# A change to a kernel

A Trainium2 kernel in raw Bass. Each change is traced through the code before it is run; then its result is given, and at the end why.

## The inputs

From the reference program:

~~~python
kernel_name = 'mk_seq_preln_d1_jaxref_r8_f879c2'
~~~

The reference program's inputs, by name, type and shape:

~~~text
L0_attn_x: float32 [8, 512, 128]
L0_attn_w_qkv: float32 [384, 128]
L0_attn_w_proj: float32 [128, 128]
L0_attn_q_norm_w: float32 [8]
L0_attn_k_norm_w: float32 [8]
L0_ffn_signatures_raw: float32 [64, 128]
L0_ffn_knot_values: float32 [8]
L0_ffn_temperature: float32 [1]
L0_ffn_compress_w1: float32 [128, 32]
L0_ffn_compress_b1: float32 [32]
L0_ffn_compress_w2: float32 [32, 2]
L0_ffn_compress_b2: float32 [2]
L0_ffn_spline_w1: float32 [64, 2, 16]
L0_ffn_spline_b1: float32 [64, 16]
L0_ffn_spline_w2: float32 [64, 16, 1]
L0_ffn_spline_b2: float32 [64, 1]
L0_ffn_directions: float32 [64, 128]
L0_ffn_norm_gamma: float32 [128]
L0_ffn_norm_beta: float32 [128]
L0_ffn_output_scale: float32 [1]
~~~

## The kernel

This version passes the check below. Parts that the changes do not touch are left out, as marked.

~~~python
from contextlib import ExitStack
import numpy as np
import concourse.bass as bass
from concourse import mybir
F32 = mybir.dt.float32
BF16 = mybir.dt.bfloat16
ALU = mybir.AluOpType
ACT = mybir.ActivationFunctionType
AX = mybir.AxisListType
P = 128
B, T, D = 8, 512, 128
H, HD = 16, 8
TT = T // P
NT = B * TT
NQ = H // 4
NP = 3
ROWS = 6 * HD
SROWS = ROWS + NP
Q_PARTS = (0, 0, 0, 1, 1, 2)
K_PARTS = (0, 1, 2, 0, 1, 0)
SLOTS = 5
SW = 1024
VW = 32
NTILE, TPC, NCL = 64, 8, 8
GRID, COMP, KNOTS = 16, 32, 8
NSC = NCL + NTILE + COMP
NG = TT * NCL
LINKS = 23
TABW = 4 * GRID + 1 + D
EPS_LN, EPS_RMS = 1e-5, 1e-6
SCALE = HD ** -0.5
THETA = 32.0
BIG = 3.0e38
MASKED = -1.0e30
SAFE = 70.0
GROUPS = ((0, 4), (4, 6), (6, 7), (7, 8))
CHUNKS = ((0, 2), (2, 4), (4, 6), (6, 7), (7, 8))
C_ID = 0
C_MASK = C_ID + P
C_COS = C_MASK + P
C_SIN = C_COS + TT * HD
C_STEP = C_SIN + TT * HD
C_J = C_STEP + KNOTS
C_PREF = C_J + KNOTS
C_EPS = C_PREF + 8
NCONST = C_EPS + 2
V_QW = 0
V_KW = V_QW + HD
V_KNOT = V_KW + HD
V_TEMP = V_KNOT + KNOTS
# ... lines 51 to 53 left out
V_GAM = V_B2 + 2
V_BET = V_GAM + D
V_OS = V_BET + D
NVEC = V_OS + 1
# ... lines 58 to 64 left out
def build(nc, x_d, wqkv_d, wproj_d, sig_d, cw1_d, tab_d, vec_d, const_d, out_d):
    with ExitStack() as ctx:
        def sb(name, shape, dt=F32):
            return ctx.enter_context(nc.sbuf_tensor(name, shape, dt))
        def psum(name, shape):
            return ctx.enter_context(nc.psum_tensor(name, shape, F32))
        def sem(name):
            return ctx.enter_context(nc.semaphore(name))
# ... lines 73 to 77 left out
        vec = sb("vec", [P, NVEC])
# ... lines 79 to 136 left out
        mvc = sb("mvc", [P, NT, 2])
        lnrc = sb("lnrc", [P, 6, NT])
# ... lines 139 to 142 left out
        scratch = nc.dram_tensor("stacks", [B, 2, H, 6, HD, T], BF16, kind="Internal").ap()
        (const_in, w_in, x0_in, x1_in, xr_in, out_done, scr_done,
# ... lines 145 to 148 left out
         s_ready, exp_done, masks_ready, v_moved, v_ready, pv_done, o_copied, ot_done, rec_done, on_done,
         op_done, onT_done, pr_done, x1_done,
         stat2, mv2, ln2, r02, nw2, xf1_ready, xf_stored, xt_done, xfT_done, sc_done, sc_copied,
         beyond_ready, smax_ready, smax_read, nmax_step, nmax_ready, shift_ps, shift_ready, shift_in,
         prep_dve, end_step, scaled, weighted, mag_ready, y_ready, ex_done, gate_step, u7_ready, line_step, line_ready, sel_ready, hot_ready, hot_done,
         hotT_ready, got_done, got_copied, hid_ready, gelu_done, prod_ready, comp_ready, tanh_done,
         stat3, mv3, ln3, r03, nw3, yn_ready, ygb_ready, out_ready) = [sem(n) for n in (
            "const_in w_in x0_in x1_in xr_in out_done scr_done "
            "wsc_ready rope_ready zeros_ready "
            "stat1 mv1 ln1 r01 nw1 xn_ready t1_done xnT_done z_done z_copied sq_done "
            "ss_done lnq rq0 nwq rq_done zn_done rope_a rope_b qkr_done "
            "kt_done p1_done rest_done p2_done parts_done "
            "s_ready exp_done masks_ready v_moved v_ready pv_done o_copied ot_done rec_done on_done "
            "op_done onT_done pr_done x1_done "
            "stat2 mv2 ln2 r02 nw2 xf1_ready xf_stored xt_done xfT_done sc_done sc_copied "
            "beyond_ready smax_ready smax_read nmax_step nmax_ready shift_ps shift_ready shift_in "
            "prep_dve end_step scaled weighted mag_ready y_ready ex_done gate_step u7_ready line_step line_ready sel_ready hot_ready hot_done "
            "hotT_ready got_done got_copied hid_ready gelu_done prod_ready comp_ready tanh_done "
            "stat3 mv3 ln3 r03 nw3 yn_ready ygb_ready out_ready").split()]
        stack_in = [sem(f"stack_in{j}") for j in range(NQ)]
        hidf = hid[:, :, :, :].rearrange("p b t n -> p (b t) n")
        gotf = got[:, :, :, :].rearrange("p b t n -> p (b t) n")
        prod0 = zn[:, :, :].rearrange("p t (a n) -> p (t a) n", n=COMP)
        prod1 = qkr[:, :, :, :].rearrange("p t k (a n) -> p (t k a) n", n=COMP)
        m01 = rest[:, :, :].rearrange("p a (t n) -> p a t n", n=GRID)
        xsf = xs[:, :, :, :].rearrange("p b t d -> p (b t) d")
        xff = xf[:, :, :, :].rearrange("p b t d -> p (b t) d")
# ... lines 176 to 184 left out
        def over_batches(eng, body):
            for b in range(2):
                body(b)
            with eng.Fori(2, B - 3) as b:
                body(b)
            for b in range(B - 3, B):
                body(b)
        def either(eng, main):
# ... lines 193 to 196 left out
            with eng.Else():
                main(False)
        def tiles_of(batches):
            return slice(batches[0] * TT, batches[1] * TT)
        def place(b):
            return b if isinstance(b, int) else 2
        def later(i, n):
            return i >= n if isinstance(i, int) else True
        @block.sync
        def _(sp):
            sp.dma_start(const[:, :], const_d).then_inc(const_in, 16)
            sp.dma_start(xs[:, 0], x_d[0].rearrange("(t p) d -> p t d", p=P)).then_inc(x0_in, 16)
            sp.dma_start(vec[:, :], vec_d.broadcast_to([P, NVEC])).then_inc(w_in, 16)
            sp.dma_start(wqkv[:, :], wqkv_d).then_inc(w_in, 16)
            sp.dma_start(xs[:, 1], x_d[1].rearrange("(t p) d -> p t d", p=P)).then_inc(x1_in, 16)
            sp.dma_start(sig[:, :], sig_d).then_inc(w_in, 16)
            sp.dma_start(wproj[:, :], wproj_d).then_inc(w_in, 16)
            sp.dma_start(wsc[:, NCL + NTILE:NSC], cw1_d).then_inc(w_in, 16)
            sp.dma_start(tab[0:NTILE, :], tab_d).then_inc(w_in, 16)
            sp.dma_start(tab[NTILE:P, :], tab_d).then_inc(w_in, 16)
            for i in range(2, B):
                sp.dma_start(xs[:, i], x_d[i].rearrange("(t p) d -> p t d", p=P)).then_inc(xr_in, 16)
            def store_parts(i):
                for qk, rows in enumerate((Q_PARTS, K_PARTS)):
                    sp.wait_ge(parts_done, i * 2 + (qk + 1))
                    for r in range(6):
                        sp.dma_start(scratch[i, qk, :, r], parts[:, qk, rows[r], :]).then_inc(scr_done, 16)
            def load_stack(i, j):
                if later(i, 1):
                    sp.wait_ge(s_ready, (i - 1) * (NQ * SLOTS) + (j + 1) * SLOTS)
                for qk, st in ((0, stq), (1, stk)):
                    for hh in range(2):
# ... lines 229 to 232 left out
            def load_stacks(i):
                sp.wait_ge(scr_done, (i + 1) * (12 * 16))
                for j in range(NQ):
                    load_stack(i, j)
            store_parts(0)
            sp.wait_ge(zeros_ready, 2)
            load_stacks(0)
            store_parts(1)
            def body(b):
                k = place(b)
                if k < B - 1:
                    load_stacks(b + 1)
                if k < B - 2:
                    store_parts(b + 2)
            over_batches(sp, body)
            for k, (lo, hi) in enumerate(CHUNKS):
                sp.wait_ge(out_ready, k + 1)
                for i in range(lo, hi):
                    sp.dma_start(out_d[i].rearrange("(t p) d -> p t d", p=P), xs[:, i]).then_inc(out_done, 16)
            sp.wait_ge(out_done, B * 16)
        @block.tensor
        def _(pe):
            def transposes(dst, srcs):
                for t, s in enumerate(srcs):
                    ins = nc.tensor.transpose(dst[:, t * P:(t + 1) * P], s, ident)
                return ins
# ... lines 259 to 272 left out
            def qk_transposed(i, qk):
                if qk == 0:
                    pe.wait_ge(qkr_done, i + 1)
                    pe.wait_ge(z_copied, (i + 1 if later(i, 1) else 2) * TT)
                    if later(i, 4):
                        pe.wait_ge(got_copied, 2 * i - 6)
# ... lines 279 to 341 left out
            def quad_transposed(b, j, free, value):
                n = b * NQ + j
                pe.wait_ge(o_copied, n + 1)
                if free is not None:
                    pe.wait_ge(free, value)
                transposes(psC, [oT[:, j % 2, t * P:(t + 1) * P] for t in range(TT)]).then_inc(ot_done, 1)
            def heads_transposed(i):
                pe.wait_ge(on_done, (i + 1) * NQ)
                transposes(psC, [on[:, t, :] for t in range(TT)]).then_inc(op_done, 1)
            def output_projection(i):
                pe.wait_ge(onT_done, i + 1)
                for t in range(TT):
                    ins = nc.tensor.matmul(psC[:, t * D:(t + 1) * D], turned[:, t * P:(t + 1) * P], wproj[:, :],
                                           start=True, stop=True)
                ins.then_inc(pr_done, 1)
            def router_transposed(i, free, value):
                pe.wait_ge(xf1_ready, i + 1)
                pe.wait_ge(free, value)
                transposes(psC, [xf1[:, t, :] for t in range(TT)]).then_inc(xt_done, 1)
            def router_scores(i):
                pe.wait_ge(xfT_done, i + 1)
                for t in range(TT):
                    ins = nc.tensor.matmul(psC[:, t * NSC:(t + 1) * NSC], turned[:, t * P:(t + 1) * P], wsc[:, :],
                                           start=True, stop=True)
                ins.then_inc(sc_done, 1)
            def hot_transposed(i):
                pe.wait_ge(hot_ready, i + 1)
                if isinstance(i, int) and i >= B - 4:
                    pe.wait_ge(rest_done, 2 * B)
                else:
                    pe.wait_ge(z_copied, (i + 5) * TT)
                if later(i, 1):
                    pe.wait_ge(got_copied, 2 * i)
                transposes(psA, [hot[:, 2 * u:2 * u + 2, :].rearrange("p t n -> p (t n)") for u in range(2)])\
                    .then_inc(hot_done, 1)
            def gather(i, a):
                if a == 0:
                    pe.wait_ge(hotT_ready, i + 1)
                else:
                    pe.wait_ge(got_copied, 2 * i + 1)
                half = slice(NTILE * a, NTILE * (a + 1))
                for u in range(2):
                    ins = nc.tensor.matmul(psA[:, u * 256:u * 256 + TABW], hotT[half, u * P:(u + 1) * P], tab[half, :],
                                           start=True, stop=True)
                ins.then_inc(got_done, 1)
            def body(b, exact):
                k = place(b)
                for s in range(NQ * SLOTS):
                    j = s // SLOTS
                    bb, jj = (b, j + 1) if j < NQ - 1 else (b + 1, 0)
                    if j < NQ - 1 or k < B - 1:
                        if exact and s % SLOTS == 0:
                            maxima(bb, jj)
                        scores(bb, jj, s % SLOTS)
                    if s % SLOTS > 0:
                        attend(b, j, (0, 2, 1, 3)[s % SLOTS - 1])
                    if k < B - 2:
                        if s == 1:
                            norm_transposed(b + 2)
                        if s in (3, 5, 7, 9):
                            project(b + 2, (s - 3) // 2)
                        if s == 17:
                            qk_transposed(b + 2, 0)
                        if s == 19:
                            qk_transposed(b + 2, 1)
                    if k >= 2:
                        if s == 11:
                            hot_transposed(b - 2)
                        if s in (13, 15):
                            gather(b - 2, (s - 13) // 2)
                    if k >= 1:
                        if s == 1:
                            quad_transposed(b - 1, 3, on_done, b * NQ - 1)
                        if s == 3:
                            heads_transposed(b - 1)
                        if s == 5:
                            output_projection(b - 1)
                        if s == 10:
                            router_transposed(b - 1, on_done, b * NQ + 1)
                        if s == 12:
                            router_scores(b - 1)
                    if s == 7:
                        quad_transposed(b, 0, x1_done if k >= 1 else None, b)
                    if s == 14:
                        if k >= 1:
                            quad_transposed(b, 1, sc_copied, b)
                        else:
                            quad_transposed(b, 1, on_done, 1)
                    if s == 17:
                        quad_transposed(b, 2, on_done, b * NQ + 2)
            def last_ones():
                i = B - 1
                quad_transposed(i, 3, on_done, B * NQ - 1)
                heads_transposed(i)
                output_projection(i)
                hot_transposed(i - 1)
                gather(i - 1, 0)
                router_transposed(i, x1_done, B)
                gather(i - 1, 1)
                router_scores(i)
                hot_transposed(i)
                gather(i, 0)
                gather(i, 1)
            pe.wait_ge(const_in, 16)
            pe.wait_ge(w_in, 7 * 16)
            for i in range(2):
# ... lines 448 to 465 left out
        def _(act):
            def exp_tables():
                nc.scalar.preload_act_table_set("natural_log_exp_and_others")
            exp_tables()
            def rsqrt_start(out, tmp, in_, scale, eps, log_sem, done_sem, i):
                nc.scalar.activation(tmp, in_, ACT.Ln, bias=eps, scale=scale).then_inc(log_sem, 1)
                act.wait_ge(log_sem, i + 1)
                nc.scalar.activation(out, tmp, ACT.Exp, scale=-0.5).then_inc(done_sem, 1)
            def norm1(i):
                act.wait_ge(mv1, i + 1)
                rsqrt_start(lnr[:, 1, :], lnr[:, 0, :], mv[:, :, 1], 1.0, eps_ln, ln1, r01, i)
            def norm2(i):
                act.wait_ge(mv2, i + 1)
                rsqrt_start(lnrb[:, 1, :], lnrb[:, 0, :], mvb[:, :, 1], 1.0, eps_ln, ln2, r02, i)
            def norm_heads(i):
                act.wait_ge(ss_done, 2 * i + 2)
                rsqrt_start(rr[:, 1, :], rr[:, 5, :], rr[:, 0, :], 1.0 / HD, eps_rms, lnq, rq0, i)
# ... lines 483 to 496 left out
            def copy_heads(i):
                act.wait_ge(op_done, i + 1)
                nc.scalar.activation(turned[:, :], psC[:, :], ACT.Copy).then_inc(onT_done, 1)
            def copy_router(i):
                act.wait_ge(xt_done, i + 1)
                nc.scalar.activation(turned[:, :], psC[:, :], ACT.Copy).then_inc(xfT_done, 1)
            def gate_exp(i, r):
                if r == 0:
                    act.wait_ge(sc_copied, i + 1)
                    if later(i, 1):
                        act.wait_ge(u7_ready, 2 * i)
                    nc.scalar.activation(ex[:, :].rearrange("p (t c) -> p t c", c=NCL), sc[:, :, 0:NCL], ACT.Exp,
                                         scale=nrt[:, 0:1]).then_inc(ex_done, 1)
                else:
                    act.wait_ge(sel_ready, i + 1)
                    nc.scalar.activation(ex[:, :], sel[:, :], ACT.Exp, scale=nrt[:, 0:1]).then_inc(ex_done, 1)
            def copy_hot(i):
                act.wait_ge(hot_done, i + 1)
                nc.scalar.activation(hotT[:, :], psA[:, 0:2 * P], ACT.Copy).then_inc(hotT_ready, 1)
            def copy_got(i, a):
                act.wait_ge(got_done, 2 * i + (a + 1))
                src = psA[:, :].rearrange("p (t n) -> p t n", t=2)
                nc.scalar.activation(got[:, i, a:TT:2, :], src[:, :, 0:TABW], ACT.Copy).then_inc(got_copied, 1)
            def gelu(g):
                c = tiles_of(GROUPS[g])
                act.wait_ge(hid_ready, GROUPS[g][1])
                nc.scalar.activation(hidf[:, c, :], hidf[:, c, :], ACT.Gelu).then_inc(gelu_done, 1)
            def tanh(g):
                c = tiles_of(GROUPS[g])
                act.wait_ge(comp_ready, g + 1)
                nc.scalar.activation(comp[:, :, c], comp[:, :, c], ACT.Tanh).then_inc(tanh_done, 1)
            def last_norm(k):
                c = tiles_of(CHUNKS[k])
                act.wait_ge(mv3, k + 1)
                rsqrt_start(lnrc[:, 1, c], lnrc[:, 0, c], mvc[:, c, 1], 1.0, eps_ln, ln3, r03, k)
            def load_shift(b, j):
# ... lines 533 to 538 left out
            def body(b, exact):
                k = place(b)
                for s in range(NQ * SLOTS):
                    j = s // SLOTS
                    bb, jj = (b, j + 1) if j < NQ - 1 else (b + 1, 0)
                    if j < NQ - 1 or k < B - 1:
                        if exact and s % SLOTS == 0:
                            load_shift(bb, jj)
                        exponentials(bb, jj, s % SLOTS)
                    if k < B - 2:
                        if s in (3, 5, 7, 9):
                            copy_projected(b + 2, (s - 3) // 2)
                        if s == 11:
                            norm_heads(b + 2)
                    if k < B - 3 and s == 8:
                        norm1(b + 3)
                    if k >= 2:
                        if s == 12:
                            copy_hot(b - 2)
                        if s in (13, 15):
                            copy_got(b - 2, (s - 13) // 2)
                    if k >= 1:
                        if s == 4:
                            copy_heads(b - 1)
                        if s == 7:
                            norm2(b - 1)
                        if s == 11:
                            copy_router(b - 1)
                        if s == 14 and k < B - 1:
                            gate_exp(b - 1, 0)
                        if s == 19 and k < B - 1:
                            gate_exp(b - 1, 1)
                    if (k, s) == (B - 2, 0):
                        gelu(0)
                        exp_tables()
                    if (k, s) == (B - 2, 18):
                        tanh(0)
                        gelu(1)
                        exp_tables()
                    if (k, s) == (B - 1, 9):
                        last_norm(0)
                    if (k, s) == (B - 1, 14):
                        tanh(1)
                        gelu(2)
                        exp_tables()
                        last_norm(1)
            def last_ones():
                i = B - 1
                gate_exp(i - 1, 0)
                copy_heads(i)
                gate_exp(i - 1, 1)
                norm2(i)
                copy_hot(i - 1)
                copy_got(i - 1, 0)
                copy_router(i)
                copy_got(i - 1, 1)
                last_norm(2)
                gate_exp(i, 0)
                gelu(3)
                nc.scalar.preload_act_table_set("exp_and_others")
                gate_exp(i, 1)
                tanh(2)
                tanh(3)
                exp_tables()
                copy_hot(i)
                copy_got(i, 0)
                copy_got(i, 1)
                last_norm(3)
                last_norm(4)
            act.wait_ge(const_in, 16)
            norm1(0)
            for t in range(TT):
                copy_projected(0, t)
            norm1(1)
# ... lines 613 to 626 left out
        def _(dve):
            ncv = nc.vector
            def prepare():
# ... lines 630 to 632 left out
                def link(ins):
                    n[0] += 1
                    ins.then_inc(prep_dve, 1)
                    dve.wait_ge(prep_dve, n[0])
# ... lines 637 to 646 left out
                link(ncv.tensor_scalar(sg[:, 0, 0:NCL], csum[:, 0], 0.0, None, ALU.is_lt))
                ncv.tensor_tensor(wsc[:, 0:NCL], csum[:, 1], sg[:, 0, 0:NCL], ALU.subtract).then_inc(wsc_ready, 1)
                link(ncv.tensor_scalar(nrt[:, 0:1], vec[:, V_TEMP:V_TEMP + 1], 1e-6, None, ALU.add))
                link(ncv.reciprocal(nrt[:, 1:2], nrt[:, 0:1]))
# ... lines 651 to 675 left out
            def carry():
                ncv.memset(gap[:, :], 0.0)
# ... lines 678 to 686 left out
            def refine(v_in, scale, eps, r, buf, nw, i):
                ncv.tensor_scalar(buf[:, 2, :], v_in, scale, eps, ALU.mult, ALU.add)
                ncv.tensor_tensor(buf[:, 3, :], r, r, ALU.mult).then_inc(nw, 1)
                dve.wait_ge(nw, 3 * i + 1)
                ncv.scalar_tensor_tensor(buf[:, 2, :], buf[:, 2, :], -0.5, buf[:, 3, :], ALU.mult, ALU.mult)\
                   .then_inc(nw, 1)
                dve.wait_ge(nw, 3 * i + 2)
                return ncv.scalar_tensor_tensor(buf[:, 4, :], buf[:, 2, :], 1.5, r, ALU.add, ALU.mult)\
                    .then_inc(nw, 1)
            def norm1_stats(i):
                if isinstance(i, int) and i < 2:
                    dve.wait_ge((x0_in, x1_in)[i], 16)
                else:
                    dve.wait_ge(xr_in, 16 * (B - 2))
                stats(xs[:, i], st6, mv, stat1, mv1, i)
            def norm1(i):
                dve.wait_ge(r01, i + 1)
                refine(mv[:, :, 1], 1.0, EPS_LN, lnr[:, 1, :], lnr, nw1, i)
                dve.wait_ge(nw1, 3 * i + 3)
                if later(i, 1):
                    dve.wait_ge(t1_done, i)
                for t in range(TT):
                    ins = ncv.tensor_scalar(xn[:, t, :], xs[:, i, t, :], mv[:, t, 0:1], lnr[:, 4, t:t + 1],
                                            ALU.subtract, ALU.mult)
                ins.then_inc(xn_ready, 1)
            def copy_norm(i):
                dve.wait_ge(t1_done, i + 1)
                if later(i, 1):
                    dve.wait_ge(z_done, i * TT)
                ncv.tensor_copy(xnT[:, :], psA[:, :]).then_inc(xnT_done, 1)
# ... lines 717 to 746 left out
            def rotate_sum(i):
                dve.wait_ge(rope_a, i + 1)
                dve.wait_ge(rope_b, i + 1)
                ncv.tensor_tensor(q4, q4, b4, ALU.add).then_inc(qkr_done, 1)
            def split(i, qk):
                dve.wait_ge(kt_done, 2 * i + (qk + 1))
                if qk == 0 and later(i, 1):
                    dve.wait_ge(scr_done, 12 * 16 * i)
                    dve.wait_ge(parts_done, 2 * i)
                ncv.tensor_copy(parts[:, qk, 0, :], psA[:, :]).then_inc(p1_done, 1)
                dve.wait_ge(p1_done, 2 * i + (qk + 1))
                ncv.tensor_tensor(rest[:, qk, :], psA[:, :], parts[:, qk, 0, :], ALU.subtract).then_inc(rest_done, 1)
                dve.wait_ge(rest_done, 2 * i + (qk + 1))
                ncv.tensor_copy(parts[:, qk, 1, :], rest[:, qk, :]).then_inc(p2_done, 1)
# ... lines 761 to 787 left out
            def copy_quad(b, j):
                n = b * NQ + j
                dve.wait_ge(pv_done, n + 1)
                if later(n, 2):
                    dve.wait_ge(ot_done, n - 1)
                ncv.tensor_copy(oT[:, j % 2, :], psO[:, j % 2, :]).then_inc(o_copied, 1)
            def normalise(b, j):
                n = b * NQ + j
                dve.wait_ge(ot_done, n + 1)
                o = psC[:, :].rearrange("p (t c w) -> p t c w", t=TT, w=VW)
                ncv.reciprocal(rec[:, :, :], o[:, :, :, HD]).then_inc(rec_done, 1)
                dve.wait_ge(rec_done, n + 1)
                if j == 0 and later(b, 1):
                    dve.wait_ge(op_done, b)
                ncv.tensor_tensor(on[:, :, 32 * j:32 * j + 32].rearrange("p t (c d) -> p t c d", d=HD),
                                  o[:, :, :, 0:HD], rec[:, :, :].unsqueeze(3).broadcast_to([P, TT, 4, HD]),
                                  ALU.mult).then_inc(on_done, 1)
            def residual(i):
                dve.wait_ge(pr_done, i + 1)
                ncv.tensor_tensor(xs[:, i], psC[:, :].rearrange("p (t d) -> p t d", t=TT), xs[:, i], ALU.add)\
                   .then_inc(x1_done, 1)
            def norm2_stats(i):
                dve.wait_ge(x1_done, i + 1)
                carry()
                stats(xs[:, i], st6b, mvb, stat2, mv2, i)
            def norm2(i):
                dve.wait_ge(r02, i + 1)
                refine(mvb[:, :, 1], 1.0, EPS_LN, lnrb[:, 1, :], lnrb, nw2, i)
                dve.wait_ge(nw2, 3 * i + 3)
                if later(i, 1):
                    dve.wait_ge(xt_done, i)
                    dve.wait_ge(xf_stored, i)
                for t in range(TT):
                    ins = ncv.tensor_scalar(xf1[:, t, :], xs[:, i, t, :], mvb[:, t, 0:1], lnrb[:, 4, t:t + 1],
                                            ALU.subtract, ALU.mult)
                ins.then_inc(xf1_ready, 1)
            def copy_scores(i):
                dve.wait_ge(sc_done, i + 1)
                if later(i, 1):
                    dve.wait_ge(hid_ready, i)
                    dve.wait_ge(ex_done, 2 * i)
                ncv.tensor_copy(sc[:, :, :].rearrange("p t n -> p (t n)"), psC[:, 0:TT * NSC]).then_inc(sc_copied, 1)
            def link(ins, i, n):
                ins.then_inc(gate_step, 1)
                dve.wait_ge(gate_step, i * LINKS + n)
            def gates_start(i, r):
                n = r * 12
                dve.wait_ge(ex_done, 2 * i + (r + 1))
                link(ncv.tensor_scalar(ex[:, :], ex[:, :], 1.0, None, ALU.add), i, n + 1)
                link(ncv.reciprocal(gate[:, :], ex[:, :]), i, n + 2)
                ncv.tensor_scalar(u7[:, :], gate[:, :], float(KNOTS - 1), None, ALU.mult).then_inc(u7_ready, 1)
# ... lines 839 to 858 left out
            def choose_cluster(i):
                gates_finish(i, 0, hot_c)
                c3 = hot_c[:, :].rearrange("p (t c) -> p t c", c=NCL)
                s4 = step[:, :, :].rearrange("p (t a) c -> p t a c", t=TT)
                link(ncv.tensor_tensor(s4, sc[:, :, NCL:NCL + NTILE].rearrange("p t (c a) -> p t a c", c=NCL),
                                       c3.unsqueeze(2).broadcast_to([P, TT, TPC, NCL]), ALU.mult), i, 12)
                ncv.tensor_reduce(sel[:, :].rearrange("p (t a) -> p t a", a=TPC), s4, axis=AX.X, op=ALU.add)\
                   .then_inc(sel_ready, 1)
            def choose_tile(i):
                gates_finish(i, 1, hot_t)
                c3 = hot_c[:, :].rearrange("p (t c) -> p t c", c=NCL)
                t3 = hot_t[:, :].rearrange("p (t c) -> p t c", c=NCL)
                if later(i, 1):
                    dve.wait_ge(hot_done, i)
                ncv.tensor_tensor(hot[:, :, :].rearrange("p t (c a) -> p t c a", c=NCL),
                                  c3.unsqueeze(3).broadcast_to([P, TT, NCL, TPC]),
                                  t3.unsqueeze(2).broadcast_to([P, TT, NCL, TPC]), ALU.mult).then_inc(hot_ready, 1)
            n = [0]
            def chain(ins):
                n[0] += 1
                ins.then_inc(end_step, 1)
                dve.wait_ge(end_step, n[0])
            def compress(g):
                c = tiles_of(GROUPS[g])
                dve.wait_ge(prod_ready, 2 * g + 2)
                ncv.tensor_reduce(comp[:, 0, c], prod0[:, c, :], axis=AX.X, op=ALU.add)
                chain(ncv.tensor_reduce(comp[:, 1, c], prod1[:, c, :], axis=AX.X, op=ALU.add))
                shape = [P, 2, c.stop - c.start]
                ncv.tensor_tensor(comp[:, :, c], comp[:, :, c],
                                  vec[:, V_B2:V_B2 + 2].unsqueeze(2).broadcast_to(shape), ALU.add)\
                   .then_inc(comp_ready, 1)
            def splines(g):
                c = tiles_of(GROUPS[g])
                m0, m1, m = m01[:, 0, c], m01[:, 1, c], mag[:, c]
                dve.wait_ge(tanh_done, g + 1)
                dve.wait_ge(got_copied, 2 * GROUPS[g][1])
                if g == 0:
                    dve.wait_ge(parts_done, 2 * B)
                w1 = gotf[:, c, 0:2 * GRID].rearrange("p t (a n) -> p a t n", a=2)
                for a in range(2):
                    ins = ncv.tensor_tensor(m01[:, a, c], w1[:, a],
                                            comp[:, a, c].unsqueeze(2).broadcast_to([P, c.stop - c.start, GRID]),
                                            ALU.mult)
                chain(ins)
                chain(ncv.tensor_tensor(m0, m0, m1, ALU.add))
                chain(ncv.tensor_tensor(m0, m0, gotf[:, c, 2 * GRID:3 * GRID], ALU.add))
                chain(ncv.tensor_scalar(m0, m0, 0.0, None, ALU.max))
                chain(ncv.tensor_tensor(m1, m0, gotf[:, c, 3 * GRID:4 * GRID], ALU.mult))
                chain(ncv.tensor_reduce(m, m1, axis=AX.X, op=ALU.add))
                chain(ncv.tensor_tensor(m, m, gotf[:, c, 4 * GRID], ALU.add))
                ncv.tensor_scalar(m, m, vec[:, V_OS:V_OS + 1], None, ALU.mult).then_inc(mag_ready, 1)
            def spline_out(k):
                c = tiles_of(CHUNKS[k])
                dve.wait_ge(mag_ready, k)
                for t in range(c.start, c.stop):
                    ins = ncv.scalar_tensor_tensor(xff[:, t, :], gotf[:, t, 4 * GRID + 1:TABW], mag[:, t:t + 1],
                                                   xff[:, t, :], ALU.mult, ALU.add)
                ins.then_inc(y_ready, 1)
            def end_stats(k):
                c = tiles_of(CHUNKS[k])
                dve.wait_ge(y_ready, k + 1)
                for t in range(c.start, c.stop):
                    ins = ncv.bn_stats(st6c[:, t, :], xff[:, t, :])
                ins.then_inc(stat3, 1)
                dve.wait_ge(stat3, k + 1)
                for t in range(c.start, c.stop):
                    ins = ncv.bn_aggr(mvc[:, t, :], st6c[:, t, :])
                ins.then_inc(mv3, 1)
            def norm3(k):
                c = tiles_of(CHUNKS[k])
                dve.wait_ge(r03, k + 1)
                refine(mvc[:, c, 1], 1.0, EPS_LN, lnrc[:, 1, c], lnrc[:, :, c], nw3, k)
                dve.wait_ge(nw3, 3 * k + 3)
                for t in range(c.start, c.stop):
                    ins = ncv.tensor_scalar(xff[:, t, :], xff[:, t, :], mvc[:, t, 0:1], lnrc[:, 4, t:t + 1],
                                            ALU.subtract, ALU.mult)
                ins.then_inc(yn_ready, 1)
            def residual_out(k):
                c = tiles_of(CHUNKS[k])
                dve.wait_ge(ygb_ready, k + 1)
                ncv.tensor_tensor(xsf[:, c, :], xsf[:, c, :], xff[:, c, :], ALU.add).then_inc(out_ready, 1)
            def body(b, exact):
                k = place(b)
                for s in range(NQ * SLOTS):
                    j = s // SLOTS
                    bb, jj = (b, j + 1) if j < NQ - 1 else (b + 1, 0)
                    if exact and s % SLOTS == 0 and (j < NQ - 1 or k < B - 1):
# ... lines 946 to 979 left out
                        head_norm(b + 2)
                        rotate_cos(b + 2)
                    if s == 13 and k >= 1:
                        copy_scores(b - 1)
                    if s == 15:
                        normalise(b, 1)
                        if 1 <= k < B - 1:
                            gates_start(b - 1, 0)
                        copy_quad(b, 2)
                        if k < B - 2:
                            rotate_sum(b + 2)
                    if s == 16 and 1 <= k < B - 1:
                        choose_cluster(b - 1)
                    if s == 18:
                        if k < B - 2:
                            split(b + 2, 0)
                        normalise(b, 2)
                    if s == 19 and k < B - 2:
# ... lines 998 to 1002 left out
                    if (k, s) == (B - 1, 8):
                        end_stats(0)
                    if (k, s) == (B - 1, 10):
                        compress(1)
                    if (k, s) == (B - 1, 13):
                        norm3(0)
                    if (k, s) == (B - 1, 16):
                        end_stats(1)
            def last_ones():
                i = B - 1
                copy_quad(i, 3)
                gates_start(i - 1, 0)
                normalise(i, 3)
                norm3(1)
                choose_cluster(i - 1)
                residual(i)
                norm2_stats(i)
                gates_start(i - 1, 1)
                splines(1)
                norm2(i)
                choose_tile(i - 1)
                copy_scores(i)
                end_stats(2)
                gates_start(i, 0)
                compress(2)
                norm3(2)
                choose_cluster(i)
                compress(3)
                gates_start(i, 1)
                splines(2)
                choose_tile(i)
                spline_out(3)
                end_stats(3)
                splines(3)
                spline_out(4)
                end_stats(4)
                norm3(3)
                norm3(4)
                residual_out(3)
                residual_out(4)
            norm1_stats(0)
            norm1(0)
            copy_norm(0)
            prepare()
            norm1_stats(1)
            head_sums(0, 0)
# ... lines 1049 to 1073 left out
        def _(pool):
# ... lines 1075 to 1077 left out
            ncg.memset(stq[:, :, :, :], 0.0)
            ncg.memset(vaug[:, :, :, :], 0.0).then_inc(zeros_ready, 1)
            pool.wait_ge(const_in, 16)
            pool.wait_ge(zeros_ready, 1)
            ncg.memset(vaug[:, :, :, HD:HD + 1], 1.0).then_inc(zeros_ready, 1)
            pool.wait_ge(zeros_ready, 2)
            def rotate_sin(i):
                pool.wait_ge(zn_done, i + 1)
                if later(i, 1):
                    pool.wait_ge(qkr_done, i)
                half = HD // 2
                for a, c in ((0, half), (half, 0)):
                    ins = ncg.tensor_tensor(b4[:, :, :, a:a + half], z4[:, :, :, c:c + half],
                                            sw[:, :, :, a:a + half].broadcast_to([P, 2 * TT, H, half]), ALU.mult)
                ins.then_inc(rope_b, 1)
            def split(i, qk):
                n = 2 * i + (qk + 1)
                pool.wait_ge(p2_done, n)
                ncg.tensor_tensor(parts[:, qk, 2, :], rest[:, qk, :], parts[:, qk, 1, :], ALU.subtract)\
                   .then_inc(parts_done, 1)
            def values(b, j):
                if later(b, 1):
                    pool.wait_ge(pv_done, b * NQ + (j - (NQ - 1)))
                pool.wait_ge(v_moved, b + 1)
                v = vtok[:, 1, :, 32 * j:32 * j + 32].rearrange("p t (c d) -> p t c d", d=HD)
                ncg.tensor_tensor(vaug[:, :, 4 * j:4 * j + 4, 0:HD], v,
                                  one.unsqueeze(1).broadcast_to([P, TT, 4, HD]), ALU.mult)\
                   .then_inc(v_ready, 1)
            def move_values(i):
                pool.wait_ge(z_copied, (i + 1) * TT)
                if later(i, 1):
                    pool.wait_ge(v_ready, i * NQ)
                ncg.tensor_tensor(vtok[:, 1], vtok[:, 0], one.broadcast_to([P, TT, D]), ALU.mult).then_inc(v_moved, 1)
            def lines(i, r):
                n = 2 * (2 * i + r)
                shape = [P, NG, KNOTS - 1]
                pool.wait_ge(u7_ready, 2 * i + (r + 1))
                ncg.tensor_tensor(line[:, :, :], u7[:, :].unsqueeze(2).broadcast_to(shape),
                                  const[:, C_J:C_J + KNOTS - 1].unsqueeze(1).broadcast_to(shape), ALU.subtract)\
                   .then_inc(line_step, 1)
                pool.wait_ge(line_step, n + 1)
                ncg.tensor_tensor(line[:, :, :], line[:, :, :], dk[:, :].unsqueeze(1).broadcast_to(shape), ALU.mult)\
                   .then_inc(line_step, 1)
                pool.wait_ge(line_step, n + 2)
                ncg.tensor_tensor(line[:, :, :], line[:, :, :],
                                  vec[:, V_KNOT:V_KNOT + KNOTS - 1].unsqueeze(1).broadcast_to(shape), ALU.add)\
                   .then_inc(line_ready, 1)
            def hidden(i):
                pool.wait_ge(sc_copied, i + 1)
                ncg.tensor_tensor(hid[:, i], sc[:, :, NCL + NTILE:NSC],
                                  vec[:, V_B1:V_B1 + COMP].unsqueeze(1).broadcast_to([P, TT, COMP]), ALU.add)\
                   .then_inc(hid_ready, 1)
            def store_xf(i):
                pool.wait_ge(xf1_ready, i + 1)
                ncg.tensor_tensor(xf[:, i], xf1[:, :, :], one.broadcast_to([P, TT, D]), ALU.mult).then_inc(xf_stored, 1)
            def products(g):
                c = tiles_of(GROUPS[g])
                pool.wait_ge(gelu_done, g + 1)
                if g == 0:
                    pool.wait_ge(kt_done, 2 * B)
                for a, prod in enumerate((prod0, prod1)):
                    w2 = vec[:, V_W2 + a * COMP:V_W2 + (a + 1) * COMP]
                    ncg.tensor_tensor(prod[:, c, :], hidf[:, c, :],
                                      w2.unsqueeze(1).broadcast_to([P, c.stop - c.start, COMP]), ALU.mult)\
                       .then_inc(prod_ready, 1)
            def scale_shift(k):
                c = tiles_of(CHUNKS[k])
                shape = [P, c.stop - c.start, D]
                pool.wait_ge(yn_ready, k + 1)
                ncg.tensor_tensor(xff[:, c, :], xff[:, c, :],
                                  vec[:, V_GAM:V_GAM + D].unsqueeze(1).broadcast_to(shape), ALU.mult)\
                   .then_inc(scaled, 1)
                pool.wait_ge(scaled, k + 1)
                ncg.tensor_tensor(xff[:, c, :], xff[:, c, :],
                                  vec[:, V_BET:V_BET + D].unsqueeze(1).broadcast_to(shape), ALU.add)\
                   .then_inc(ygb_ready, 1)
            def spline_out(k, group):
                c = tiles_of(CHUNKS[k])
                direction = gotf[:, c, 4 * GRID + 1:TABW]
                pool.wait_ge(mag_ready, group + 1)
                ncg.tensor_tensor(direction, direction,
                                  mag[:, c].unsqueeze(2).broadcast_to([P, c.stop - c.start, D]), ALU.mult)\
                   .then_inc(weighted, 1)
                pool.wait_ge(weighted, k + 1)
                ncg.tensor_tensor(xff[:, c, :], xff[:, c, :], direction, ALU.add).then_inc(y_ready, 1)
            def residual_out(k):
                c = tiles_of(CHUNKS[k])
                pool.wait_ge(ygb_ready, k + 1)
                ncg.tensor_tensor(xsf[:, c, :], xsf[:, c, :], xff[:, c, :], ALU.add).then_inc(out_ready, 1)
            def body(b):
                k = place(b)
                if k >= 1:
                    values(b, 3)
                if k < B - 1:
                    move_values(b + 1)
                if k >= 2:
                    lines(b - 2, 1)
                if k == B - 1:
                    products(1)
                    spline_out(0, 0)
                if k < B - 1:
                    values(b + 1, 0)
                if k == B - 2:
                    products(0)
                if k >= 1:
                    store_xf(b - 1)
                if k == B - 1:
                    spline_out(1, 0)
                if k < B - 1:
                    values(b + 1, 1)
                if k < B - 2:
                    rotate_sin(b + 2)
                if k >= 1:
                    hidden(b - 1)
                if k < B - 1:
                    values(b + 1, 2)
                if 1 <= k < B - 1:
                    lines(b - 1, 0)
                if k == B - 1:
                    products(2)
                    scale_shift(0)
                if k < B - 2:
                    split(b + 2, 0)
                    split(b + 2, 1)
            def last_ones():
                i = B - 1
                lines(i - 1, 0)
                residual_out(0)
                lines(i - 1, 1)
                scale_shift(1)
                store_xf(i)
                spline_out(2, 1)
                hidden(i)
                lines(i, 0)
                products(3)
                residual_out(1)
                lines(i, 1)
                scale_shift(2)
                residual_out(2)
                scale_shift(3)
                scale_shift(4)
            pool.wait_ge(rope_ready, 1)
            move_values(0)
            for j in range(NQ):
                values(0, j)
            for i in range(2):
                rotate_sin(i)
# ... lines 1225 to 1246 left out
def kernel(**inputs):
# ... lines 1248 to 1268 left out
    args = [nc.dram_tensor(k, v.shape, mybir.dt.from_np(v.dtype), kind="ExternalInput").ap()
            for k, v in arrays.items()]
    out = nc.dram_tensor("out", (B, T, D), F32, kind="ExternalOutput").ap()
# ... lines 1272 to 1275 left out
~~~

## The check

Each version is built for the chip and then run in the instruction-level simulator with its race detector on. The run must end, and the outputs must be finite and agree with the reference within bounds. A version can fail by a data race, a semaphore race, a deadlock, NaN or inf, wrong values, a read of memory that it has not written, or a refusal by the build. The simulator fills memory that was never written with NaN and refuses most reads of bytes that still belong to an earlier tile.

## Change 1, to the kernel above

~~~diff
--- before.py
+++ after.py
@@ -152,7 +152,7 @@
          beyond_ready, smax_ready, smax_read, nmax_step, nmax_ready, shift_ps, shift_ready, shift_in,
          prep_dve, end_step, scaled, weighted, mag_ready, y_ready, ex_done, gate_step, u7_ready, line_step, line_ready, sel_ready, hot_ready, hot_done,
          hotT_ready, got_done, got_copied, hid_ready, gelu_done, prod_ready, comp_ready, tanh_done,
-         stat3, mv3, ln3, r03, nw3, yn_ready, ygb_ready, out_ready) = [sem(n) for n in (
+         stat3, mv3, ln3, r03, nw3, yn_ready, centred, beta_in, out_ready) = [sem(n) for n in (
             "const_in w_in x0_in x1_in xr_in out_done scr_done "
             "wsc_ready rope_ready zeros_ready "
             "stat1 mv1 ln1 r01 nw1 xn_ready t1_done xnT_done z_done z_copied sq_done "
@@ -164,7 +164,7 @@
             "beyond_ready smax_ready smax_read nmax_step nmax_ready shift_ps shift_ready shift_in "
             "prep_dve end_step scaled weighted mag_ready y_ready ex_done gate_step u7_ready line_step line_ready sel_ready hot_ready hot_done "
             "hotT_ready got_done got_copied hid_ready gelu_done prod_ready comp_ready tanh_done "
-            "stat3 mv3 ln3 r03 nw3 yn_ready ygb_ready out_ready").split()]
+            "stat3 mv3 ln3 r03 nw3 yn_ready centred beta_in out_ready").split()]
         stack_in = [sem(f"stack_in{j}") for j in range(NQ)]
         hidf = hid[:, :, :, :].rearrange("p b t n -> p (b t) n")
         gotf = got[:, :, :, :].rearrange("p b t n -> p (b t) n")
@@ -434,11 +434,11 @@
                 quad_transposed(i, 3, on_done, B * NQ - 1)
                 heads_transposed(i)
                 output_projection(i)
+                router_transposed(i, x1_done, B)
+                router_scores(i)
                 hot_transposed(i - 1)
                 gather(i - 1, 0)
-                router_transposed(i, x1_done, B)
                 gather(i - 1, 1)
-                router_scores(i)
                 hot_transposed(i)
                 gather(i, 0)
                 gather(i, 1)
@@ -564,7 +564,7 @@
                             norm2(b - 1)
                         if s == 11:
                             copy_router(b - 1)
-                        if s == 14 and k < B - 1:
+                        if s == 14:
                             gate_exp(b - 1, 0)
                         if s == 19 and k < B - 1:
                             gate_exp(b - 1, 1)
@@ -581,29 +581,29 @@
                         tanh(1)
                         gelu(2)
                         exp_tables()
+                    if (k, s) == (B - 1, 19):
                         last_norm(1)
             def last_ones():
                 i = B - 1
-                gate_exp(i - 1, 0)
+                gate_exp(i - 1, 1)
                 copy_heads(i)
-                gate_exp(i - 1, 1)
                 norm2(i)
+                copy_router(i)
                 copy_hot(i - 1)
+                gate_exp(i, 0)
                 copy_got(i - 1, 0)
-                copy_router(i)
                 copy_got(i - 1, 1)
-                last_norm(2)
-                gate_exp(i, 0)
                 gelu(3)
                 nc.scalar.preload_act_table_set("exp_and_others")
+                tanh(2)
                 gate_exp(i, 1)
-                tanh(2)
                 tanh(3)
                 exp_tables()
+                last_norm(2)
                 copy_hot(i)
+                last_norm(3)
                 copy_got(i, 0)
                 copy_got(i, 1)
-                last_norm(3)
                 last_norm(4)
             act.wait_ge(const_in, 16)
             norm1(0)
@@ -933,10 +933,24 @@
                     ins = ncv.tensor_scalar(xff[:, t, :], xff[:, t, :], mvc[:, t, 0:1], lnrc[:, 4, t:t + 1],
                                             ALU.subtract, ALU.mult)
                 ins.then_inc(yn_ready, 1)
-            def residual_out(k):
+            def centre(k):
                 c = tiles_of(CHUNKS[k])
-                dve.wait_ge(ygb_ready, k + 1)
-                ncv.tensor_tensor(xsf[:, c, :], xsf[:, c, :], xff[:, c, :], ALU.add).then_inc(out_ready, 1)
+                dve.wait_ge(mv3, k + 1)
+                for t in range(c.start, c.stop):
+                    ins = ncv.scalar_tensor_tensor(xff[:, t, :], xff[:, t, :], mvc[:, t, 0:1],
+                                                   vec[:, V_GAM:V_GAM + D], ALU.subtract, ALU.mult)
+                ins.then_inc(centred, 1)
+            def finish(k):
+                c = tiles_of(CHUNKS[k])
+                dve.wait_ge(r03, k + 1)
+                refine(mvc[:, c, 1], 1.0, EPS_LN, lnrc[:, 1, c], lnrc[:, :, c], nw3, k)
+                dve.wait_ge(nw3, 3 * k + 3)
+                dve.wait_ge(centred, k - 2)
+                dve.wait_ge(beta_in, k + 1)
+                for t in range(c.start, c.stop):
+                    ins = ncv.scalar_tensor_tensor(xsf[:, t, :], xff[:, t, :], lnrc[:, 4, t:t + 1], xsf[:, t, :],
+                                                   ALU.mult, ALU.add)
+                ins.then_inc(out_ready, 1)
             def body(b, exact):
                 k = place(b)
                 for s in range(NQ * SLOTS):
@@ -983,12 +997,12 @@
                         copy_scores(b - 1)
                     if s == 15:
                         normalise(b, 1)
-                        if 1 <= k < B - 1:
+                        if k >= 1:
                             gates_start(b - 1, 0)
                         copy_quad(b, 2)
                         if k < B - 2:
                             rotate_sum(b + 2)
-                    if s == 16 and 1 <= k < B - 1:
+                    if s == 16 and k >= 1:
                         choose_cluster(b - 1)
                     if s == 18:
                         if k < B - 2:
@@ -1006,40 +1020,38 @@
                         compress(1)
                     if (k, s) == (B - 1, 13):
                         norm3(0)
-                    if (k, s) == (B - 1, 16):
+                    if (k, s) == (B - 1, 18):
                         end_stats(1)
             def last_ones():
                 i = B - 1
                 copy_quad(i, 3)
-                gates_start(i - 1, 0)
+                gates_start(i - 1, 1)
                 normalise(i, 3)
-                norm3(1)
-                choose_cluster(i - 1)
+                splines(1)
                 residual(i)
                 norm2_stats(i)
-                gates_start(i - 1, 1)
-                splines(1)
                 norm2(i)
                 choose_tile(i - 1)
                 copy_scores(i)
+                gates_start(i, 0)
+                norm3(1)
+                choose_cluster(i)
+                compress(2)
+                gates_start(i, 1)
                 end_stats(2)
-                gates_start(i, 0)
-                compress(2)
-                norm3(2)
-                choose_cluster(i)
                 compress(3)
-                gates_start(i, 1)
+                choose_tile(i)
                 splines(2)
-                choose_tile(i)
                 spline_out(3)
                 end_stats(3)
+                centre(3)
                 splines(3)
                 spline_out(4)
                 end_stats(4)
-                norm3(3)
-                norm3(4)
-                residual_out(3)
-                residual_out(4)
+                finish(3)
+                centre(4)
+                finish(4)
+                norm3(2)
             norm1_stats(0)
             norm1(0)
             copy_norm(0)
@@ -1140,17 +1152,18 @@
                     ncg.tensor_tensor(prod[:, c, :], hidf[:, c, :],
                                       w2.unsqueeze(1).broadcast_to([P, c.stop - c.start, COMP]), ALU.mult)\
                        .then_inc(prod_ready, 1)
-            def scale_shift(k):
+            def add_beta(k):
                 c = tiles_of(CHUNKS[k])
-                shape = [P, c.stop - c.start, D]
+                pool.wait_ge(xf1_ready, CHUNKS[k][1])
+                ncg.tensor_tensor(xsf[:, c, :], xsf[:, c, :],
+                                  vec[:, V_BET:V_BET + D].unsqueeze(1).broadcast_to([P, c.stop - c.start, D]), ALU.add)\
+                   .then_inc(beta_in, 1)
+            def scale(k):
+                c = tiles_of(CHUNKS[k])
                 pool.wait_ge(yn_ready, k + 1)
                 ncg.tensor_tensor(xff[:, c, :], xff[:, c, :],
-                                  vec[:, V_GAM:V_GAM + D].unsqueeze(1).broadcast_to(shape), ALU.mult)\
+                                  vec[:, V_GAM:V_GAM + D].unsqueeze(1).broadcast_to([P, c.stop - c.start, D]), ALU.mult)\
                    .then_inc(scaled, 1)
-                pool.wait_ge(scaled, k + 1)
-                ncg.tensor_tensor(xff[:, c, :], xff[:, c, :],
-                                  vec[:, V_BET:V_BET + D].unsqueeze(1).broadcast_to(shape), ALU.add)\
-                   .then_inc(ygb_ready, 1)
             def spline_out(k, group):
                 c = tiles_of(CHUNKS[k])
                 direction = gotf[:, c, 4 * GRID + 1:TABW]
@@ -1162,7 +1175,8 @@
                 ncg.tensor_tensor(xff[:, c, :], xff[:, c, :], direction, ALU.add).then_inc(y_ready, 1)
             def residual_out(k):
                 c = tiles_of(CHUNKS[k])
-                pool.wait_ge(ygb_ready, k + 1)
+                pool.wait_ge(scaled, k + 1)
+                pool.wait_ge(beta_in, k + 1)
                 ncg.tensor_tensor(xsf[:, c, :], xsf[:, c, :], xff[:, c, :], ALU.add).then_inc(out_ready, 1)
             def body(b):
                 k = place(b)
@@ -1172,6 +1186,9 @@
                     move_values(b + 1)
                 if k >= 2:
                     lines(b - 2, 1)
+                if k == B - 2:
+                    add_beta(0)
+                    add_beta(1)
                 if k == B - 1:
                     products(1)
                     spline_out(0, 0)
@@ -1191,31 +1208,31 @@
                     hidden(b - 1)
                 if k < B - 1:
                     values(b + 1, 2)
-                if 1 <= k < B - 1:
+                if k >= 1:
                     lines(b - 1, 0)
                 if k == B - 1:
                     products(2)
-                    scale_shift(0)
+                    scale(0)
                 if k < B - 2:
                     split(b + 2, 0)
                     split(b + 2, 1)
             def last_ones():
                 i = B - 1
-                lines(i - 1, 0)
-                residual_out(0)
                 lines(i - 1, 1)
-                scale_shift(1)
+                add_beta(2)
+                spline_out(2, 1)
                 store_xf(i)
-                spline_out(2, 1)
                 hidden(i)
                 lines(i, 0)
                 products(3)
+                add_beta(3)
+                add_beta(4)
+                lines(i, 1)
+                residual_out(0)
+                scale(1)
                 residual_out(1)
-                lines(i, 1)
-                scale_shift(2)
+                scale(2)
                 residual_out(2)
-                scale_shift(3)
-                scale_shift(4)
             pool.wait_ge(rope_ready, 1)
             move_values(0)
             for j in range(NQ):
~~~

### Trace

1. The hunks, in order.
- Semaphores: `ygb_ready` goes, `centred` and `beta_in` come, in both lists.
- PE `last_ones`: the router pair for batch 7 moves ahead of `hot_transposed(6)` (psC, psA, `turned`).
- ACT body: `gate_exp(6, 0)` at (7,14); `last_norm(1)` moves to (7,19).
- ACT `last_ones`: reordered; `last_norm(2)` comes after `tanh(3)`.
- DVE: `residual_out` is replaced by `centre` (xff, mvc, vec gamma) and `finish` (lnrc, nw3, xsf).
- DVE body: `gates_start`/`choose_cluster` now also at k=7; `end_stats(1)` at (7,18).
- DVE `last_ones`: reordered; `finish(3)`, `finish(4)`, then `norm3(2)` last.
- Pool: `scale_shift` splits into `add_beta` (xsf, `beta_in`) and `scale` (xff, `scaled`); `residual_out` waits on both; body and `last_ones` are reordered.

2. Names. Both lists end `yn_ready centred beta_in out_ready`, in the same order, so the unpacking matches. One semaphore more is created, and the printed names number roughly 110 against the 256 on the core, of which some are reserved. The printed code keeps no use of `ygb_ready`: its waits were in the two `residual_out`s and its increment in `scale_shift`, all rewritten.

3. PE tail. Can the router of batch 7 go first? `router_transposed` waits `xf1_ready >= 8` and `x1_done >= 8`. DVE runs `residual(7)`, `norm2_stats(7)`, `norm2(7)` before `choose_tile(6)`, so xf1 does not need PE's later `hot_transposed(6)`. `copy_router` on ACT comes after `norm2(7)` and before `copy_hot(6)`, matching PE. `router_scores` overwrites psC only after `xfT_done >= 8`, by which time psC has been copied. This closes.

4. ACT at k=7. `gate_exp(6,0)` at s=14 waits `sc_copied >= 7`, from DVE `copy_scores(6)` at s=13, and `u7_ready >= 12`, from batch 5. It precedes `tanh(1)` and `gelu(2)`, so Exp runs on the tables left by `exp_tables()`. DVE `gates_start(6,0)` at s=15 waits `ex_done >= 13`, and Pool's `lines(6,0)` waits `u7_ready >= 13` and stands before `products(2)`. Pool reaches it through `hidden(6)`, which needs only `sc_copied >= 7`. No cycle shows; `gates_finish` is partly left out.

5. `end_stats(1)` at (7,18) waits `y_ready >= 2`, from Pool's `spline_out(1, 0)`, itself waiting `mag_ready >= 1`. ACT's `last_norm(1)` at s=19 waits `mv3 >= 2`. DVE's `norm3(1)` waits `r03 >= 2`. These counts agree.

6. `add_beta`: does it overwrite xs while something still reads the old value? Chunk 1 (batches 2, 3) waits `xf1_ready >= 4`; that increment sits on the last `tensor_scalar` of `norm2(3)`, which reads xs, and residual and statistics of the batch precede it. Chunks 2, 3, 4 wait for 6, 7, 8 in the same way. The operands are SBUF, fp32, with gamma or beta broadcast from `vec`; Pool reads no PSUM. Closed by `pool.wait_ge(xf1_ready, CHUNKS[k][1])`.

7. DVE `last_ones`, front part, with values. `gates_start(6,1)` needs `ex_done >= 14`; ACT's first tail call gives it, after `sel_ready >= 7` from (7,16). `splines(1)` needs `tanh_done >= 2` and `got_copied >= 12`, both met in the body. `copy_scores(7)` needs `sc_done >= 8`, `hid_ready >= 7`, `ex_done >= 14`: met. `gates_start(7,0)` needs `ex_done >= 15`: ACT passes `copy_hot(6)` once `choose_tile(6)` has released PE, then `gate_exp(7,0)`. `compress(2)` needs `prod_ready >= 6`; `products(2)` ran in Pool's body. `gates_start(7,1)` needs 16: ACT does `gelu(3)`, then `tanh(2)` on `comp_ready >= 3`, then the exponential. All reached.

8. Middle. `end_stats(2)` waits `y_ready >= 3` from Pool's `spline_out(2, 1)`. `compress(3)` waits `prod_ready >= 8`; Pool reaches `products(3)` after `lines(7,0)`. `splines(2)`, `spline_out(3)` (`mag_ready >= 3`) and `end_stats(3)` follow, then `centre(3)`: `mv3 >= 4` is DVE's own earlier increment. `splines(3)` needs `got_copied >= 16`; ACT gets there through `last_norm(2)` (`mv3 >= 3`), `copy_hot(7)`, `last_norm(3)` (`mv3 >= 4`), `copy_got`. `end_stats(4)` then raises `mv3` to 5. DVE therefore arrives at `finish(3)`.

9. `finish(3)`: do the counts of `nw3` fit the new order? `refine` increments `nw` three times and waits by index: `dve.wait_ge(nw, 3 * i + 1)` after the first increment, then `3 * i + 2`. On DVE the earlier users of `nw3` are `norm3(0)` at (7,13), taking it 0→3, and `norm3(1)`, taking it 3→6. `norm3(2)` now stands after `finish(4)`.
`finish(3)` passes `r03 >= 4` and calls `refine(..., nw3, k)` with k=3. Its `tensor_tensor` raises `nw3` from 6 to 7; the next line waits for 3·3+1 = 10.

10. Could anything else raise `nw3`? The semaphore is passed only to `refine` in `norm3` and `finish`, which DVE alone calls. Before the change the tail ran `norm3` 1, 2, 3, 4 in that order after 0 in the body, so 9 was present when index 3 began. A second `norm3(2)` in the unprinted body lines is excluded by those same counts and by the data it needs: `end_stats(2)` occurs only in the tail. The three missing increments lie behind the blocked wait on the same in-order instruction stream, so DVE stops at 7 against 10 on every schedule.

11. Consequences. Pool blocks in `scale(2)` on `yn_ready >= 3`, since `norm3(2)` never runs; SP blocks at `out_ready >= 3`, after `residual_out(0)` and `residual_out(1)` have given 2. ACT may finish `last_norm(4)`, which unblocks nobody.

12. Remaining place: `out_ready`. SP stores chunk k at `k + 1`, while DVE's `finish` and Pool's `residual_out` would both increment it, with no wait ordering `finish(3)` after `residual_out(2)`. That would let different increments meet one wait. But the increment in `finish` stands after the stuck wait and is never issued, so this fault stays latent.

13. Ranking: the wait for 10 on `nw3` is certain and comes before the latent `out_ready` race. The accesses before it traced as ordered. The forecast is a hang in DVE's `finish(3)`.

Verdict before the run: it deadlocks (chance of passing: 3 in 100).

### Result

The version deadlocked.

~~~text
DeadlockException: Deadlock detected!
simulate(): machine quiescent with 8 timeline(s) still parked — deadlock:
  Core 0: DVE waits for an instruction of its own.
  The program has branches, so an instruction said to be still to come may never run.
  Core 0: DVE is stuck at I-11242 (TensorScalarPtr, kernel.py:691): nw3 (Sem194) is 7 and must be >= 10. DVE I-11242 (TensorScalarPtr, kernel.py:691) would add 1, but DVE is stuck at it; 7 more instructions would add to it.
  Core 0: PL is stuck at I-11640 (TensorTensor, kernel.py:1164): yn_ready (Sem195) is 2 and must be >= 3. DVE I-11286 (TensorScalarPtr, kernel.py:933) would add 1, but comes 31 instructions after I-11242, where DVE is stuck.
  Core 0: ACT is stuck at I-11650 (EventSemaphore, just after kernel.py:473): barrier_Pool_Activation_PE_DVE_SP_release (Sem97) is 0 and must be >= 1. PL I-11659 (EventSemaphore) would add 4, but comes 6 instructions after I-11640, where PL is stuck.
  Core 0: PE is stuck at I-11652 (EventSemaphore, just after kernel.py:384): barrier_Pool_Activation_PE_DVE_SP_release (Sem97) is 0 and must be >= 1. PL I-11659 (EventSemaphore) would add 4, but comes 6 instructions after I-11640, where PL is stuck.
  Core 0: SP is stuck at I-423 (DMACopy, kernel.py:251): out_ready (Sem198) is 2 and must be >= 3. PL I-11643 (TensorTensor, kernel.py:1180) would add 1, but comes 2 instructions after I-11640, where PL is stuck; 2 more instructions would add to it.
~~~

## Trying a fix

Steps 9 and 12 found both faults: DVE holds `nw3` at 7 against `finish(3)`'s 10, because `norm3(2)` comes last; Pool's stop at `yn_ready` 2 follows. `norm3(2)` must precede `finish(3)`, and each `finish` must raise `out_ready` only after the earlier chunks have.

~~~diff
--- before.py
+++ after.py
@@ -948,4 +948,5 @@
                 dve.wait_ge(centred, k - 2)
                 dve.wait_ge(beta_in, k + 1)
+                dve.wait_ge(out_ready, k)
                 for t in range(c.start, c.stop):
                     ins = ncv.scalar_tensor_tensor(xsf[:, t, :], xff[:, t, :], lnrc[:, 4, t:t + 1], xsf[:, t, :],
@@ -1046,4 +1047,5 @@
                 end_stats(3)
                 centre(3)
+                norm3(2)
                 splines(3)
                 spline_out(4)
@@ -1052,5 +1054,4 @@
                 centre(4)
                 finish(4)
-                norm3(2)
             norm1_stats(0)
             norm1(0)
~~~

`nw3` now goes 6, 9, 12, 15. `norm3(2)` needs `r03 >= 3`; ACT reaches `last_norm(2)` on `comp_ready >= 4` and `mv3 >= 3`, both already given. Pool then reaches `residual_out(2)` without `finish`, so waiting for `out_ready` 3 and 4 closes no cycle and orders SP's counts. The remaining risk is a race in the tail that the hang hid, such as around `beta_in`; the printed order argues against it. Chance of passing: 88 in 100.

The patched version passed the check.

The run confirms a race-free end with both edits (not run on a chip); the `out_ready` wait was not tested alone. The `nw3` fault is cured. The try's "must raise `out_ready` only after the earlier chunks have" holds only while `finish` shares `out_ready` with `residual_out`: a semaphore of its own for `finish`, with SP's store loop mended, would do too. In the same way "`norm3(2)` must precede `finish(3)`" holds only while both use `nw3` with values computed from the chunk index, or while `finish(3)` waits for the `out_ready` increment of Pool's `residual_out(2)`, which itself needs `norm3(2)`. The wait adds order, giving up the overlap of `finish(3)`'s last loop with Pool's `scale(2)` and `residual_out(2)`.

## Why change 1 failed

The rule that decides the case, that a wait is unmeetable when the increments it lacks lie behind it on the same engine, comes from the code and the message. The Trainium skill's page on debugging hangs names unsatisfiable semaphore waits as a cause of hangs, and its PSUM page calls the VectorE queue strict FIFO, so a chip would hang too (not run). Before the change `norm3` ran in chunk order, which protected these waits.

The trace in hindsight. The forecast was right. Step 9 decided it, and step 10 closed off other sources. Step 11 is confirmed by the parked Pool and SP and by ACT waiting at the closing barrier.

Step 2's "roughly 110" is loose: after the change the printed list holds 99 names and `stack_in` adds 4, so 103. Nothing hung on it.

Step 4 leaned on `gates_finish` and is false in "partly left out": none of its definition is printed. The run got past it. The second fault of step 12 was not reached in the failing run. The patched version closes it with `dve.wait_ge(out_ready, k)` in `finish`, but no run showed that race by itself.

To carry over. When a change reorders calls that share a semaphore whose wait values are computed from a call index, replay the count in the new issue order: every increment that a wait needs must be able to arrive while the wait is blocked or have been made before it, so none of them may be queued behind it on the same engine.
